# A change to a kernel

A Trainium2 kernel in raw Bass. Each change is traced through the code before it is run; then its result is given, and at the end why.

## The inputs

From the reference program:

~~~python
kernel_name = 'mk_gnn_ffn_d1_gnn_r32_b158f8'
~~~

The reference program's inputs, by name, type and shape:

~~~text
x: float32 [3125, 256]
src: int32 [50000]
dst: int32 [50000]
edge_weight: float32 [50000]
L0_gnn_w_nbr: float32 [256, 256]
L0_gnn_w_own: float32 [256, 256]
L0_gnn_bias: float32 [256]
L0_ffn_Wr: float32 [256, 8]
L0_ffn_br: float32 [8]
L0_ffn_ln_g: float32 [8, 256]
L0_ffn_ln_b: float32 [8, 256]
L0_ffn_W1: float32 [8, 256, 1024]
L0_ffn_b1: float32 [8, 1024]
L0_ffn_W2: float32 [8, 1024, 256]
L0_ffn_b2: float32 [8, 256]
~~~

## The kernel

This version passes the check below. Parts that the changes do not touch are left out, as marked.

~~~python
from contextlib import ExitStack
import concourse.bass as bass
from concourse import mybir
P = 128
F32 = mybir.dt.float32
I32 = mybir.dt.int32
U32 = mybir.dt.uint32
ALU = mybir.AluOpType
ACT = mybir.ActivationFunctionType
AX = mybir.AxisListType
ds = bass.ds
FRONT = 32
CG = 8
RING = 3
EPS = 1e-5
BUCKET = 4096
EDGES_A_ROW = 16
ROOT_SEED = float(0x5F3759DF - (3 << 23) - (1 << 31))
def gnn_moe(nc, x, src_t, dst_t, wgt_t, w_nbr, w_own, bias, Wr, br, W1x, W2, out):
    D = x.shape[1]
    NROW = x.shape[0]
    NT = NROW // P
    N = 3125
    NCH = src_t.shape[1]
    NG = NCH // CG
    E = br.shape[0]
    H = W2.shape[1] // E // D * P
    KD, KH = D // P, H // P
    WX = W1x.shape[1]
    AT_B1, AT_G, AT_B, AT_B2 = KD * H, KD * H + KH, KD * H + KH + KD, KD * H + KH + 2 * KD
    ROW = D + 2
    TG = 5
    NTG = NT // TG
    BY_ACT = 4
    SLOTS = RING * CG
    Q = 4
    NQ = SLOTS // Q
    LEAD = 3
    SOON = LEAD + 3
    THIRD = NT - 5
    FIRST = 2 * (NT - 1 - LEAD) + 1
    EARLY = FIRST + 4
    SURE = -(-2 * N // P)
    LEFT = E * (P - 1)
    MT = EARLY + (LEFT + 2 * P + LEFT) // P
    TRASH = NROW
    PAD_AT = E * BUCKET
    NW, NX, NY = 3, 4, 4
    LATE = [FIRST - 7, FIRST - 5]
    TAIL = [FIRST - 3, LATE[0], FIRST - 2, FIRST - 1, LATE[1]]
    ADDS = [a for a in range(FIRST - 3) if a not in LATE] + TAIL + list(range(FIRST, MT))
    assert NG == 2 * NT - 1 and KD == 2 and NT == TG * NTG and WX == AT_B2 + D and NTG * TG * D <= NW * WX
    assert FRONT + N <= NROW and NROW + P <= BUCKET and EARLY <= SURE and MT > SURE
    def added(a):
        return ADDS.index(a) + 1
    def tiles_of(i):
        if i < LEAD:
            return []
        return list(range(2 * (i - LEAD) + (i > THIRD), 2 * (i + 1 - LEAD) + (i >= THIRD)))
    def enough(a):
        return min((a if a <= 2 * (THIRD - LEAD) + 1 else a - 1) // 2 + LEAD - 2, NT - 1)
    ctx = ExitStack()
    with ctx:
        def sb(name, cols, dt=F32, parts=P):
            return ctx.enter_context(nc.sbuf_tensor(name, [parts, cols], dt))
        def bank(name, n=1):
            return ctx.enter_context(nc.psum_tensor(name, [P, n, 512], F32))
        def sem(name):
            return ctx.enter_context(nc.semaphore(name))
        tab = nc.dram_tensor("tab", [NROW, D], F32).ap()
        sums = nc.dram_tensor("sums", [NROW, D], F32).ap()
        buckets = nc.dram_tensor("buckets", [PAD_AT + 2 * P, ROW], F32).ap()
        w2_sb = sb("w2_sb", E * KH * D)
        wx = sb("wx", NW * WX)
        xg_stage = [wx[:, k * TG * D:(k + 1) * TG * D] for k in range(NTG)]
        G = sb("G", SLOTS * D)
        S = sb("S", SLOTS * P)
        xs = sb("xs", NT * D)
        hid_t = sb("hid_t", 2 * KH * P)
        dst_row, inside = hid_t[:, 0:NCH], hid_t[:, NCH:2 * NCH]
        dst_sb = sb("dst_sb", NCH, I32)
        idx = sb("idx", NCH, I32)
# ... lines 83 to 86 left out
        own_place, own_place_i = sb("own_place", 2), sb("own_place_i", 2, I32)
        wnbr_sb, wown_sb = sb("wnbr_sb", KD * D), sb("wown_sb", KD * D)
        ident, iota_f, ones, lower = sb("ident", P), sb("iota_f", P), sb("ones", P), sb("lower", P)
        bias_sb, br_sb, wr_sb = sb("bias_sb", D), sb("br_sb", E), sb("wr_sb", KD * E)
        node_id = sb("node_id", NT)
        iota_e, bucket_at, bucket_key = sb("iota_e", 2 * E), sb("bucket_at", E), sb("bucket_key", E)
# ... lines 93 to 102 left out
        rstd, nmr_x = sb("rstd", NT), sb("nmr_x", NT)
        own_t, xn_t = sb("own_t", KD * P), sb("xn_t", 2 * D)
        agg = sb("agg", 3 * KD * P)
        agg_v = agg[:, :].rearrange("p (s k n) -> p s k n", s=3, k=KD)
        st1, mv1, st2, mv2 = sb("st1", 6), sb("mv1", 2), sb("st2", 6), sb("mv2", 2)
        vs, root = sb("vs", 2 * 4), sb("root", 2 * 8)
        nmr = sb("nmr", 1)
        z, z_t = sb("z", D), sb("z_t", KD * P)
        zrow = sb("zrow", 2 * 2 * ROW)
        zrow_v = zrow[:, :].rearrange("p (b k c) -> p b k c", b=2, k=2)
        lg, m8, i8, i_f = sb("lg", E), sb("m8", 8), sb("i8", 8, U32), sb("i_f", 2)
        masks, both = sb("masks", 2 * 2 * E), sb("both", 2 * E)
        so_far = sb("so_far", (NT + 1) * E)
        gap, th = sb("gap", 1), sb("th", 1)
        place, placed, place_f = sb("place", E), sb("placed", 2 * E), sb("place_f", 2)
        place_i = sb("place_i", 2 * 2, I32)
        waiting, key, most, hot, at_e, at_f = (
            sb("waiting", E), sb("key", E), sb("most", 1), sb("hot_e", E), sb("at_e", E), sb("at_f", 1))
        fresh_i, fresh, is_new = sb("fresh_i", 1, I32), sb("fresh", 1), sb("is_new", MT)
        tile_row, tile_e, tile_used = sb("tile_row", MT, I32), sb("tile_e", MT, I32), sb("tile_used", MT, I32)
        xe, xe_t = sb("xe", NX * ROW), sb("xe_t", 2 * KD * P)
        y, y_idx = sb("y", NY * D), sb("y_idx", MT, I32)
        ps_agg = bank("ps_agg", 2)
        ps_h = bank("ps_h", 2)
        ps_t = bank("ps_t")
        ps_o = bank("ps_o")
        ps_x = bank("ps_x")
        ps_z = bank("ps_z")
        ps_l, ps_r = ps_x[:, 0, D:D + E], ps_x[:, 0, D + 16:D + 16 + 2 * E]
        x_in = [sem(f"x_in{g}") for g in range(NTG)]
        idx_in, raw_stat, raw_std, raw_scale, raw_ready, r_again = (
            sem("idx_in"), sem("raw_stat"), sem("raw_std"), sem("raw_scale"), sem("raw_ready"), sem("r_again"))
        edges_in, wgt_in, small_in, w2_in = sem("edges_in"), sem("wgt_in"), sem("small_in"), sem("w2_in")
        consts_ready, pool_step, dve_step = sem("consts_ready"), sem("pool_step"), sem("dve_step")
        var_ready, std_ready, rstd_ready = sem("var_ready"), sem("std_ready"), sem("rstd_ready")
        xn_by_act, xn_by_dve = sem("xn_by_act"), sem("xn_by_dve")
        xn_out = sem("xn_out")
        idx_ready, edge_tables, bad_summed, bad_ready = (
            sem("idx_ready"), sem("edge_tables"), sem("bad_summed"), sem("bad_ready"))
        r_gathered = [sem(f"r_gathered{k}") for k in range(CG)]
        r_staged, r_s, r_done, r_added, r_clear, r_out, r_tab = (
            sem("r_staged"), sem("r_s"), sem("r_done"), sem("r_added"), sem("r_clear"), sem("r_out"), sem("r_tab"))
        carried = sem("carried")
        gathered = [sem(f"gathered{k}") for k in range(NQ)]
        s_ready, group_done, group_added = sem("s_ready"), sem("group_done"), sem("group_added")
        own_ready, own_tr, own_copied, nbr_done, x1_ready, x1_out = (
            sem("own_ready"), sem("own_tr"), sem("own_copied"), sem("nbr_done"), sem("x1_ready"), sem("x1_out"))
        z_ready, z_tr, z_copied, zn_scale, zn_ready = (
            sem("z_ready"), sem("z_tr"), sem("z_copied"), sem("zn_scale"), sem("zn_ready"))
        logit_done, logit_taken, masks_ready, gap_ready, th_ready = (
            sem("logit_done"), sem("logit_taken"), sem("masks_ready"), sem("gap_ready"), sem("th_ready"))
        rank_done, rank_taken, place_ready, in_bucket = (
            sem("rank_done"), sem("rank_taken"), sem("place_ready"), sem("in_bucket"))
        tile_ready, pads_ready, pads_out = sem("tile_ready"), sem("pads_ready"), sem("pads_out")
        trash_out = sem("trash_out")
        w_in = [sem(f"w_in{k}") for k in range(NW)]
        xe_in = [sem(f"xe_in{k}") for k in range(NX)]
        m_tr, m_xt, m_h, m_g, m_o, m_yb, m_y, m_sum = (
            sem("m_tr"), sem("m_xt"), sem("m_h"), sem("m_g"), sem("m_o"), sem("m_yb"), sem("m_y"), sem("m_sum"))
        x_v = x.rearrange("(g t p) d -> g p t d", g=NTG, p=P)
        xn_v = tab.rearrange("(g t p) d -> g p t d", g=NTG, p=P)
        def outputs_of(a):
            if a in LATE:
                return xs[:, LATE.index(a) * D:(LATE.index(a) + 1) * D]
            return y[:, a % NY * D:(a % NY + 1) * D]
        block = ctx.enter_context(nc.Block())
        @block.sync
        def _(sp):
            sp.dma_start(idx[:, :], src_t).then_inc(idx_in, 16)
            sp.dma_start(dst_sb[:, :], dst_t).then_inc(edges_in, 16)
            for g in range(NTG):
                sp.dma_start(xs[:, g * TG * D:(g + 1) * TG * D].rearrange("p (t d) -> p t d", t=TG),
                             x_v[g]).then_inc(x_in[g], 16)
            sp.dma_start(wgt_sb[:, :], wgt_t).then_inc(wgt_in, 16)
            sp.dma_start(wnbr_sb[:, :].rearrange("p (k n) -> p k n", k=KD),
                         w_nbr.rearrange("(k p) n -> p k n", p=P)).then_inc(small_in, 16)
            sp.dma_start(wown_sb[:, :].rearrange("p (k n) -> p k n", k=KD),
                         w_own.rearrange("(k p) n -> p k n", p=P)).then_inc(small_in, 16)
            sp.dma_start(bias_sb[:, :], bias.rearrange("(a n) -> a n", a=1).to_broadcast([P, D])
# ... lines 182 to 184 left out
            sp.dma_start(wr_sb[:, :], Wr).then_inc(small_in, 16)
            for g in range(NTG):
                sp.wait_ge(xn_by_act, g + 1)
                sp.wait_ge(xn_by_dve, g + 1)
                sp.dma_start(xn_v[g], xg_stage[g].rearrange("p (t d) -> p t d", t=TG)).then_inc(xn_out, 16)
            sp.wait_ge(xn_out, 16 * NTG)
            def store(t):
                sp.wait_ge(x1_ready, t + 1)
                if t:
                    sp.wait_ge(x1_out, 16 * t)
                sp.dma_start(out[t * P:(t + 1) * P, :], xs[:, t * D:(t + 1) * D]).then_inc(x1_out, 16)
            def weights(a):
                sp.wait_ge(tile_ready, a + 1)
                e = sp.value_load(tile_e[0:1, a:a + 1], min_val=0, max_val=E - 1)
                if a >= NW:
                    sp.wait_ge(m_yb, a - NW + 1)
                sp.dma_start(wx[:, a % NW * WX:(a % NW + 1) * WX], W1x[ds(e * P, P), :]).then_inc(w_in[a % NW], 16)
            def tokens(a):
                sp.wait_ge(tile_ready, a + 1)
                r = sp.value_load(tile_row[0:1, a:a + 1], min_val=0, max_val=PAD_AT - P)
                sp.wait_ge(in_bucket, 32 * (enough(a) + 1))
                if a == 0:
                    sp.wait_ge(pads_out, 16 * E)
                if a >= NX:
                    sp.wait_ge(m_y, a - NX + 1)
                sp.dma_start(xe[:, a % NX * ROW:(a % NX + 1) * ROW], buckets[ds(r, P), :]).then_inc(xe_in[a % NX], 16)
            def out_weights(e):
                sp.dma_start(w2_sb[:, e * KH * D:(e + 1) * KH * D], W2[:, e * KH * D:(e + 1) * KH * D]
                             ).then_inc(w2_in, 16)
            def padding():
                sp.wait_ge(pool_step, 6)
                sp.wait_ge(pads_ready, 1)
                sp.dma_start(out[TRASH:TRASH + P, :], pad[:, 0:D]).then_inc(trash_out, 16)
                for e in range(E):
                    sp.dma_start(buckets[e * BUCKET:e * BUCKET + P, :], pad[:, :]).then_inc(pads_out, 16)
            for i in range(NT - 1):
                if i >= 1:
                    store(i - 1)
                if i == 0:
# ... lines 224 to 226 left out
                    padding()
                elif i == 1:
                    for e in range(E // 2, E):
                        out_weights(e)
# ... lines 231 to 246 left out
            def loads_from(a):
                sp.wait_ge(tile_ready, a + 1)
                with sp.If(sp.value_load(tile_used[0:1, a:a + 1], min_val=0, max_val=1)):
                    tokens(a)
                    weights(a)
                    if a + 1 < MT:
                        loads_from(a + 1)
# ... lines 254 to 257 left out
        def _(pool):
            for t, v in ((ident, 0.0), (lower, 1.0), (ones, 1.0), (eps_sb, EPS), (pad, 0.0), (so_far, 0.0)):
                pool.memset(t[:, :], v).then_inc(pool_step, 1)
            for k, v in enumerate((1.0, 64.0, 16.0, 4.0)):
# ... lines 262 to 264 left out
            pool.wait_ge(pool_step, 6)
            pool.affine_select(out=ident[:, :], in_=ident[:, :], compare_op=ALU.not_equal, fill=1.0, base=0,
                               pattern=[[-1, P]], channel_multiplier=1).then_inc(consts_ready, 1)
            pool.affine_select(out=lower[:, :], in_=lower[:, :], compare_op=ALU.is_ge, fill=0.0, base=-1,
                               pattern=[[1, P]], channel_multiplier=-1).then_inc(consts_ready, 1)
            def iota(to, pattern, base, by_row):
                pool.iota(to, pattern, base=base, channel_multiplier=by_row,
                          allow_small_or_imprecise_dtypes=True).then_inc(consts_ready, 1)
# ... lines 273 to 280 left out
            pool.iota(pad[:, D:D + 1], [[1, 1]], base=TRASH, channel_multiplier=1,
                      allow_small_or_imprecise_dtypes=True).then_inc(pads_ready, 1)
            def gather(to, at, done, rows=tab):
                pool.indirect_dma_start(out=to, out_offset=None, in_=rows,
                                        in_offset=bass.IndirectOffsetOnAxis(ap=at, axis=0)).then_inc(done, 16)
            pool.wait_ge(idx_ready, 1)
            for c in range(SLOTS):
                gather(G[:, c * D:(c + 1) * D], idx[:, c:c + 1], gathered[c // Q], x)
            pool.wait_ge(xn_out, 16 * NTG)
            pool.wait_ge(bad_ready, 1)
            bad = pool.value_load(bad_i[0:1, 0:1], min_val=0, max_val=1)
# ... lines 292 to 311 left out
            def gathers(g, part=slice(0, CG)):
                if g >= RING and part.start == 0:
                    pool.wait_ge(group_done, g - RING + 1)
                for c in range(g * CG, (g + 1) * CG)[part]:
                    s = c % SLOTS
                    gather(G[:, s * D:(s + 1) * D], idx[:, c:c + 1], gathered[c // Q % NQ])
            def to_buckets(t):
                pool.wait_ge(place_ready, t + 1)
                pool.wait_ge(zn_ready, t + 1)
                if t:
                    pool.wait_ge(in_bucket, 32 * t)
                b = t % 2
                for k in range(2):
                    pool.indirect_dma_start(
                        out=buckets, out_offset=bass.IndirectOffsetOnAxis(ap=place_i[:, 2 * b + k:2 * b + k + 1], axis=0),
                        in_=zrow[:, (2 * b + k) * ROW:(2 * b + k + 1) * ROW], in_offset=None).then_inc(in_bucket, 16)
            def add_rows(a):
                pool.wait_ge(m_y, a + 1)
                if added(a) > 1:
                    pool.wait_ge(m_sum, 16 * (added(a) - 1))
                pool.wait_ge(x1_out, 16 * (enough(a) + 1))
                if a == 0:
                    pool.wait_ge(trash_out, 16)
                pool.indirect_dma_start(
                    out=out, out_offset=bass.IndirectOffsetOnAxis(ap=y_idx[:, a:a + 1], axis=0),
                    in_=outputs_of(a), in_offset=None, compute_op=ALU.add).then_inc(m_sum, 16)
# ... lines 338 to 368 left out
            def adds_from(a):
                pool.wait_ge(tile_ready, a + 1)
                with pool.If(pool.value_load(tile_used[0:1, a:a + 1], min_val=0, max_val=1)):
                    add_rows(a)
                    if a + 1 < MT:
                        adds_from(a + 1)
                    pool.wait_ge(m_sum, 16 * added(a))
                    pool.sem_inc(carried, 1)
# ... lines 377 to 379 left out
        def _(dve):
            steps = [0]
            def step(ins):
                ins.then_inc(dve_step, 1)
                steps[0] += 1
                return steps[0]
            def after(n):
                dve.wait_ge(dve_step, n)
            def row_stats(g):
                dve.wait_ge(x_in[g], 16)
                o = g % 2 * TG * 6
                for t in range(TG):
                    last = dve.bn_stats(stat[:, o + t * 6:o + t * 6 + 6],
                                        xs[:, (g * TG + t) * D:(g * TG + t + 1) * D])
                after(step(last))
                for t in range(TG):
                    last = dve.bn_aggr(mv[:, 2 * (g * TG + t):2 * (g * TG + t) + 2], stat[:, o + t * 6:o + t * 6 + 6])
                last.then_inc(var_ready, 1)
# ... lines 398 to 427 left out
            for g in range(NTG):
# ... lines 429 to 435 left out
                dve.scalar_tensor_tensor(out=nmr_x[:, at], in0=mv[:, 2 * g * TG:2 * (g + 1) * TG:2], scalar=-1.0,
                                         in1=rstd[:, at], op0=ALU.mult, op1=ALU.mult).then_inc(rstd_ready, 1)
                for t in range(BY_ACT, TG):
                    c = g * TG + t
                    last = dve.tensor_scalar(xg_stage[g][:, t * D:(t + 1) * D], xs[:, c * D:(c + 1) * D],
                                             mv[:, 2 * c:2 * c + 1], rstd[:, c:c + 1], ALU.subtract, ALU.mult)
                last.then_inc(xn_by_dve, 1)
            def raw_stats(g):
                for c in range(g * CG, (g + 1) * CG):
                    if c % Q == 0:
                        dve.wait_ge(gathered[c // Q], 16 * Q)
                    last = dve.bn_stats(stat_r[:, c % CG * 6:c % CG * 6 + 6], G[:, c * D:(c + 1) * D])
                after(step(last))
                for c in range(g * CG, (g + 1) * CG):
                    last = dve.bn_aggr(mv_r[:, 2 * c:2 * c + 2], stat_r[:, c % CG * 6:c % CG * 6 + 6])
                last.then_inc(raw_stat, 1)
            def raw_scales(g):
                at = slice(g * CG, (g + 1) * CG)
                dve.wait_ge(raw_std, g + 1)
                after(step(dve.reciprocal(rstd_r[:, at], rstd_r[:, at])))
                dve.scalar_tensor_tensor(out=nmr_r[:, at], in0=mv_r[:, 2 * g * CG:2 * (g + 1) * CG:2], scalar=-1.0,
                                         in1=rstd_r[:, at], op0=ALU.mult, op1=ALU.mult).then_inc(raw_scale, 1)
            def one_hot(g, k):
                c = g * CG + k
                if g >= NG:
                    return
                s = c % SLOTS
                if k == 0 and g >= RING:
                    dve.wait_ge(group_done, g - RING + 1)
                last = dve.tensor_scalar(S[:, s * P:(s + 1) * P], iota_f[:, :], rel[:, c:c + 1], wgt_sb[:, c:c + 1],
                                         ALU.is_equal, ALU.mult)
                if k == CG - 1:
                    last.then_inc(s_ready, 1)
# ... lines 469 to 479 left out
            with dve.If(bad):
# ... lines 481 to 484 left out
                with dve.Fori(0, NT) as w:
                    with dve.Fori(0, NG) as g:
# ... lines 487 to 494 left out
                        dve.wait_ge(r_added, w * NG + g + 1)
                        dve.tensor_tensor(acc, acc, ps_x[:, 0, 0:D], ALU.add).then_inc(r_added, 1)
                    dve.wait_ge(r_out, 16 * w + 16)
                    dve.sem_inc(carried, 1)
# ... lines 499 to 524 left out
            def add_group(g):
                t, odd = g // 2, g % 2
                dve.wait_ge(group_done, g + 1)
                if g:
                    dve.wait_ge(group_added, g)
                if odd and t >= 2:
                    dve.wait_ge(nbr_done, t - 1)
                half = P // 2
                ps = ps_agg[:, odd, 0:KD * P].rearrange("p (k n) -> p k n", k=KD)
                old = agg_v[:, t % 3, :, odd * half:(odd + 1) * half]
                new = agg_v[:, (t + odd) % 3, :, (1 - odd) * half:(2 - odd) * half]
                if g:
                    dve.tensor_tensor(old, old, ps[:, :, 0:half], ALU.add)
                else:
                    dve.tensor_copy(old, ps[:, :, 0:half])
                dve.tensor_copy(new, ps[:, :, half:P]).then_inc(group_added, 1)
            def inverse_root(var, k, n, hots):
# ... lines 542 to 553 left out
                for j in range(3):
                    one_hot(hots, 3 + j)
                    after(n)
                    n = step(dve.tensor_scalar(r[:, 4:5], r[:, j + 1:j + 2], r[:, j + 1:j + 2], v[:, j + 1:j + 2],
                                               ALU.mult, ALU.mult))
                    after(n)
                    to = r[:, j + 2:j + 3] if j < 2 else r[:, 5:6]
                    n = step(dve.scalar_tensor_tensor(out=to, in0=r[:, 4:5], scalar=-3.0, in1=r[:, j + 1:j + 2],
                                                      op0=ALU.add, op1=ALU.mult))
                return r[:, 5:6], n
            def with_bias(t):
                dve.wait_ge(own_ready, t + 1)
                return step(dve.tensor_tensor(xs[:, t * D:(t + 1) * D], xs[:, t * D:(t + 1) * D], bias_sb[:, :], ALU.add))
            def x1_and_z(t, n):
                at = xs[:, t * D:(t + 1) * D]
                after(n)
                dve.wait_ge(nbr_done, t + 1)
                dve.tensor_tensor(at, at, ps_x[:, 0, 0:D], ALU.add).then_inc(x1_ready, 1)
                dve.wait_ge(x1_ready, t + 1)
                after(step(dve.bn_stats(st1[:, :], at)))
                n = step(dve.bn_aggr(mv1[:, :], st1[:, :]))
                rs, n = inverse_root(mv1[:, 1:2], 0, n, NG)
                after(n)
                if t:
                    dve.wait_ge(z_tr, t)
                    dve.wait_ge(zn_ready, t)
                dve.tensor_scalar(z[:, :], at, mv1[:, 0:1], rs, ALU.subtract, ALU.mult).then_inc(z_ready, 1)
            def zn_scale_of(t, hots):
                dve.wait_ge(z_ready, t + 1)
                n = step(dve.bn_stats(st2[:, :], z[:, :]))
                one_hot(hots, 0)
                after(n)
                n = step(dve.bn_aggr(mv2[:, :], st2[:, :]))
                rs, n = inverse_root(mv2[:, 1:2], 1, n, hots)
                one_hot(hots, 6)
                one_hot(hots, 7)
                after(n)
                dve.scalar_tensor_tensor(out=nmr[:, :], in0=mv2[:, 0:1], scalar=-1.0, in1=rs, op0=ALU.mult, op1=ALU.mult
                                         ).then_inc(zn_scale, 1)
# ... lines 593 to 648 left out
            def next_tile(a):
                n = step(dve.tensor_tensor(key[:, :], waiting[:, :], next_row[:, :], ALU.subtract))
                after(n)
                n = step(dve.tensor_reduce(most[:, :], key[:, :], AX.X, ALU.max))
                after(n)
                m = step(dve.tensor_scalar(fresh_i[:, :], most[:, :], float(P), None, ALU.min))
                n = step(dve.tensor_scalar(hot[:, :], key[:, :], most[:, :], None, ALU.is_equal))
                if a >= SURE:
                    dve.tensor_scalar(tile_used[0:1, a:a + 1], most[0:1, :], 1.0, None, ALU.is_ge)
                after(m)
                m = step(dve.tensor_copy(fresh[:, :], fresh_i[:, :]))
                after(n)
                n = step(dve.tensor_tensor(at_e[:, :], hot[:, :], next_row[:, :], ALU.mult))
                after(m)
                m = step(dve.scalar_tensor_tensor(out=next_row[:, :], in0=hot[:, :], scalar=fresh[:, :],
                                                  in1=next_row[:, :], op0=ALU.mult, op1=ALU.add))
                after(n)
                n = step(dve.tensor_reduce(at_f[:, :], at_e[:, :], AX.X, ALU.add))
                dve.tensor_scalar(is_new[:, a:a + 1], pid[:, :], fresh[:, :], float(P), ALU.add, ALU.is_ge)
                after(n)
                n = step(dve.tensor_scalar(tile_row[0:1, a:a + 1], at_f[0:1, :], fresh[0:1, :], float(-P),
                                           ALU.add, ALU.add))
                after(n)
                dve.tensor_scalar(tile_e[0:1, a:a + 1], tile_row[0:1, a:a + 1], 12, None, ALU.arith_shift_right
                                  ).then_inc(tile_ready, 1)
                after(m)
            def rows_back(a):
                w = a % NW
                at, back = outputs_of(a), xe[:, a % NX * ROW:(a % NX + 1) * ROW]
                dve.wait_ge(m_o, a + 1)
                if a in LATE:
                    dve.wait_ge(x1_out, 16 * (LATE.index(a) + 1))
                elif a >= NY and a - NY not in LATE:
                    dve.wait_ge(m_sum, 16 * added(a - NY))
                dve.tensor_tensor(at, ps_o[:, 0, 0:D], wx[:, w * WX + AT_B2:(w + 1) * WX], ALU.add).then_inc(m_yb, 1)
                dve.tensor_copy(y_idx[:, a:a + 1], back[:, D:D + 1])
                dve.wait_ge(m_yb, a + 1)
                dve.tensor_scalar(at, at, back[:, D + 1:D + 2], is_new[:, a:a + 1], ALU.mult, ALU.mult).then_inc(m_y, 1)
            for i in range(NT - 1):
                now = tiles_of(i)
                soon = i < SOON
                if soon:
                    if i >= 1:
                        route(i - 1, NG)
                        zn_scale_of(i - 1, NG)
                else:
                    zn_scale_of(i - 1, 2 * i + 2)
                    add_group(2 * i)
                    route(i - 1, 2 * i + 3)
                last = tiles_of(i - 1)[-1:]
                if last and not soon:
                    rows_back(last[0])
                if i >= 1:
                    places(i - 1)
                    for a in tiles_of(i + 1):
                        next_tile(a)
                if last and soon:
                    rows_back(last[0])
                if soon:
                    add_group(2 * i)
                    for g in range(2 * i + 2 if i else 3, 2 * i + 4):
                        for k in range(CG):
                            one_hot(g, k)
                add_group(2 * i + 1)
                if now:
                    rows_back(now[0])
                x1_and_z(i, with_bias(i))
                for a in now[1:-1]:
                    rows_back(a)
            zn_scale_of(NT - 2, NG)
            route(NT - 2, NG)
            places(NT - 2)
            add_group(NG - 1)
# ... lines 722 to 731 left out
            for a in range(FIRST + 1, SURE):
                rows_back(a)
                for b in range(EARLY + 4 + 3 * (a - FIRST - 1), min(EARLY + 7 + 3 * (a - FIRST - 1), MT)):
                    next_tile(b)
            def backs_from(a):
                dve.wait_ge(tile_ready, a + 1)
                with dve.If(dve.value_load(tile_used[0:1, a:a + 1], min_val=0, max_val=1)):
                    rows_back(a)
                    if a + 1 < MT:
                        backs_from(a + 1)
            backs_from(SURE)
        @block.scalar
        def _(act):
            act.wait_ge(pool_step, 6)
            act.activation(vs[:, 0:1], eps_sb[:, :], ACT.Sqrt)
            def std(g):
                act.wait_ge(var_ready, g + 1)
                v = mv[:, 2 * g * TG:2 * (g + 1) * TG]
                act.activation(rstd[:, g * TG:(g + 1) * TG], v[:, 1:2 * TG:2], ACT.Sqrt, bias=eps_sb[:, :]
                               ).then_inc(std_ready, 1)
            std(0)
            for g in range(NTG):
                if g + 1 < NTG:
                    std(g + 1)
                act.wait_ge(rstd_ready, g + 1)
                for t in range(BY_ACT):
                    c = g * TG + t
                    last = act.activation(xg_stage[g][:, t * D:(t + 1) * D], xs[:, c * D:(c + 1) * D],
                                          ACT.Identity, bias=nmr_x[:, c:c + 1], scale=rstd[:, c:c + 1])
                last.then_inc(xn_by_act, 1)
            def own_rows(t):
                if t >= 2:
                    act.wait_ge(own_tr, t - 1)
                act.activation(xn_t[:, t % 2 * D:(t % 2 + 1) * D], xs[:, t * D:(t + 1) * D], ACT.Identity,
                               bias=nmr_x[:, t:t + 1], scale=rstd[:, t:t + 1]).then_inc(own_ready, 1)
            def own_copy(t):
                act.wait_ge(own_tr, t + 1)
                if t:
                    act.wait_ge(nbr_done, t)
                act.activation(own_t[:, :], ps_z[:, 0, 0:KD * P], ACT.Copy).then_inc(own_copied, 1)
            def z_copy(t):
                act.wait_ge(z_tr, t + 1)
                if t:
                    act.wait_ge(logit_done, t)
                act.activation(z_t[:, :], ps_z[:, 0, KD * P:2 * KD * P], ACT.Copy).then_inc(z_copied, 1)
            def zn_of(t):
                act.wait_ge(zn_scale, t + 1)
                if t >= 2:
                    act.wait_ge(in_bucket, 32 * (t - 1))
                for k in range(2):
                    last = act.activation(zrow_v[:, t % 2, k, 0:D], z[:, :], ACT.Identity, bias=nmr[:, :],
                                          scale=root[:, 8 + 5:8 + 6])
                last.then_inc(zn_ready, 1)
            def share(t):
                act.wait_ge(gap_ready, t + 1)
                if t:
                    act.wait_ge(place_ready, t)
                act.activation(th[:, :], gap[:, :], ACT.Tanh, scale=0.5).then_inc(th_ready, 1)
            def scaled(a):
                w, k = a % NW, a % 2
                act.wait_ge(m_tr, a + 1)
                act.wait_ge(w_in[w], 16 * (a // NW + 1))
                if a >= 2:
                    act.wait_ge(m_h, 2 * (a - 1))
                for d in range(KD):
                    last = act.activation(xe_t[:, (k * KD + d) * P:(k * KD + d + 1) * P], ps_t[:, 0, d * P:(d + 1) * P],
                                          ACT.Identity, bias=wx[:, w * WX + AT_B + d:w * WX + AT_B + d + 1],
                                          scale=wx[:, w * WX + AT_G + d:w * WX + AT_G + d + 1])
                last.then_inc(m_xt, 1)
            def gelu(a):
                w, k = a % NW, a % 2
                if a >= 2:
                    act.wait_ge(m_o, a - 1)
                for j in range(KH):
                    if j % 4 == 0:
                        act.wait_ge(m_h, 2 * a + j // 4 + 1)
                    act.activation(hid_t[:, (k * KH + j) * P:(k * KH + j + 1) * P],
                                   ps_h[:, j // 4, j % 4 * P:(j % 4 + 1) * P], ACT.Gelu,
                                   bias=wx[:, w * WX + AT_B1 + j:w * WX + AT_B1 + j + 1]).then_inc(m_g, 1)
            for g in range(RING):
                act.wait_ge(raw_stat, g + 1)
# ... lines 813 to 818 left out
                    last = act.activation(G[:, c * D:(c + 1) * D], G[:, c * D:(c + 1) * D], ACT.Identity,
                                          bias=nmr_r[:, c:c + 1], scale=rstd_r[:, c:c + 1])
                last.then_inc(raw_ready, 1)
                if g == 0:
                    own_copy(0)
            act.activation(th[:, :], eps_sb[:, :], ACT.Gelu)
            own_rows(1)
            for i in range(NT - 1):
                now = tiles_of(i)
                if i >= 1:
                    z_copy(i - 1)
                if 1 <= i < SOON:
                    share(i - 1)
                if i == LEAD:
                    scaled(now[0])
                if 1 <= i < SOON:
                    zn_of(i - 1)
                if i > LEAD:
                    scaled(now[0])
                if i >= SOON:
                    zn_of(i - 1)
                    share(i - 1)
                for a in now[0:1]:
                    gelu(a)
                if i >= 1:
                    own_copy(i)
                    own_rows(i + 1)
                for a in now[1:]:
                    scaled(a)
                    gelu(a)
            z_copy(NT - 2)
            own_copy(NT - 1)
            zn_of(NT - 2)
            share(NT - 2)
            scaled(FIRST)
            gelu(FIRST)
            z_copy(NT - 1)
# ... lines 856 to 862 left out
            def hidden_from(a):
                act.wait_ge(tile_ready, a + 1)
                with act.If(act.value_load(tile_used[0:1, a:a + 1], min_val=0, max_val=1)):
                    scaled(a)
                    gelu(a)
                    if a + 1 < MT:
                        hidden_from(a + 1)
            hidden_from(SURE)
        @block.tensor
        def _(pe):
            pe.wait_ge(edge_tables, 1)
            pe.wait_ge(pool_step, 6)
            pe.wait_ge(consts_ready, 16)
            pe.matmul(ps_x[:, 0, 0:1], ones[:, :], n_bad[:, 1:2], start=True, stop=True).then_inc(bad_summed, 1)
            def own_transpose(t):
                pe.wait_ge(own_ready, t + 1)
                if t:
                    pe.wait_ge(z_copied, t)
                for d in range(KD):
                    last = pe.transpose(ps_z[:, 0, d * P:(d + 1) * P],
                                        xn_t[:, t % 2 * D + d * P:t % 2 * D + (d + 1) * P], ident[:, :])
                last.then_inc(own_tr, 1)
            own_transpose(0)
            pe.wait_ge(small_in, 5 * 16)
            pe.wait_ge(bad_ready, 1)
            bad = pe.value_load(bad_i[0:1, 0:1], min_val=0, max_val=1)
            with pe.If(bad):
                pe.sem_inc(r_done, 1)
                with pe.Fori(0, NT) as w:
                    with pe.Fori(0, NG) as g:
                        for k in range(CG):
                            pe.wait_ge(r_gathered[k], w * (16 * NG) + g * 16 + 16)
                            if k == 0:
                                pe.wait_ge(r_s, w * NG + g + 1)
                                pe.wait_ge(r_added, w * NG + g + 1)
                            last = pe.matmul(ps_x[:, 0, 0:D], S[:, k * P:(k + 1) * P], G[:, k * D:(k + 1) * D],
                                             start=(k == 0), stop=(k == CG - 1))
                        last.then_inc(r_done, 1)
# ... lines 901 to 904 left out
            def group(g, part=range(CG)):
                for k in part:
                    c = g * CG + k
                    s = c % SLOTS
                    if g < RING:
                        pe.wait_ge(raw_ready, g + 1)
                    elif c % Q == 0:
                        pe.wait_ge(gathered[c // Q % NQ], 16 * Q * (c // SLOTS + 1))
                    if k == 0:
                        pe.wait_ge(s_ready, g + 1)
                        if g >= 2:
                            pe.wait_ge(group_added, g - 1)
                    for d in range(KD):
                        last = pe.matmul(ps_agg[:, g % 2, d * P:(d + 1) * P], G[:, s * D + d * P:s * D + (d + 1) * P],
                                         S[:, s * P:(s + 1) * P], start=(k == 0 and d == 0),
                                         stop=(k == CG - 1), skip_group_check=True)
                if CG - 1 in part:
                    last.then_inc(group_done, 1)
            def products(t, ranked):
                pe.wait_ge(own_copied, t + 1)
                if t:
                    pe.wait_ge(x1_ready, t)
                    pe.wait_ge(rank_taken, ranked)
                for d in range(KD):
                    pe.matmul(ps_x[:, 0, 0:D], own_t[:, d * P:(d + 1) * P], wown_sb[:, d * D:(d + 1) * D],
                              start=(d == 0), stop=False)
                pe.wait_ge(group_added, min(2 * t + 2, NG))
                for d in range(KD):
                    last = pe.matmul(ps_x[:, 0, 0:D], agg_v[:, t % 3, d, :], wnbr_sb[:, d * D:(d + 1) * D],
                                     start=False, stop=(d == KD - 1))
                last.then_inc(nbr_done, 1)
            def z_transpose(t):
                pe.wait_ge(z_ready, t + 1)
                pe.wait_ge(own_copied, t + 1)
                for d in range(KD):
                    last = pe.transpose(ps_z[:, 0, (KD + d) * P:(KD + d + 1) * P], z[:, d * P:(d + 1) * P], ident[:, :])
                last.then_inc(z_tr, 1)
            def logits(t):
                pe.wait_ge(z_copied, t + 1)
                if t:
                    pe.wait_ge(masks_ready, t)
                    pe.wait_ge(rank_taken, t)
                for d in range(KD):
                    last = pe.matmul(ps_l, z_t[:, d * P:(d + 1) * P], wr_sb[:, d * E:(d + 1) * E],
                                     start=(d == 0), stop=(d == KD - 1))
                last.then_inc(logit_done, 1)
            def ranks(t):
                pe.wait_ge(masks_ready, t + 1)
                if t:
                    pe.wait_ge(rank_taken, t)
                pe.matmul(ps_r, ones[:, :], so_far[:, t * E:(t + 2) * E], start=True, stop=False)
                pe.matmul(ps_r[:, 0:E], lower[:, :], both[:, t % 2 * E:(t % 2 + 1) * E], start=False, stop=True
                          ).then_inc(rank_done, 1)
            def rows_t(a):
                k = a % NX
                pe.wait_ge(xe_in[k], 16 * (a // NX + 1))
                if a:
                    pe.wait_ge(m_xt, a)
                for d in range(KD):
                    last = pe.transpose(ps_t[:, 0, d * P:(d + 1) * P], xe[:, k * ROW + d * P:k * ROW + (d + 1) * P],
                                        ident[:, :])
                last.then_inc(m_tr, 1)
            def layer1(a):
                w, k = a % NW, a % 2
                pe.wait_ge(w_in[w], 16 * (a // NW + 1))
                pe.wait_ge(m_xt, a + 1)
                for j in range(KH):
                    if a and j % 4 == 0:
                        pe.wait_ge(m_g, KH * (a - 1) + j + 4)
                    for d in range(KD):
                        at = w * WX + d * H + j * P
                        last = pe.matmul(ps_h[:, j // 4, j % 4 * P:(j % 4 + 1) * P], wx[:, at:at + P],
                                         xe_t[:, (k * KD + d) * P:(k * KD + d + 1) * P],
                                         start=(d == 0), stop=(d == KD - 1))
                    if j % 4 == 3:
                        last.then_inc(m_h, 1)
            def layer2(a):
                k = a % 2
                pe.wait_ge(tile_ready, a + 1)
                e = pe.value_load(tile_e[0:1, a:a + 1], min_val=0, max_val=E - 1)
                if a:
                    pe.wait_ge(m_yb, a)
                else:
                    pe.wait_ge(w2_in, 16 * E)
                for j in range(KH):
                    pe.wait_ge(m_g, KH * a + j + 1)
                    last = pe.matmul(ps_o[:, 0, 0:D], hid_t[:, (k * KH + j) * P:(k * KH + j + 1) * P],
                                     w2_sb[:, ds(e * (KH * D) + j * D, D)], start=(j == 0), stop=(j == KH - 1))
                last.then_inc(m_o, 1)
            for i in range(NT - 1):
                now, before = tiles_of(i), tiles_of(i - 1)
                group(2 * i, range(CG // 2))
                if i >= 1:
                    z_transpose(i - 1)
                if 1 <= i < SOON:
                    logits(i - 1)
                    group(2 * i, range(CG // 2, CG))
                else:
                    group(2 * i, range(CG // 2, CG))
                    if i >= 1:
                        logits(i - 1)
                if 1 <= i < SOON:
                    ranks(i - 1)
                if now:
                    rows_t(now[0])
                if before:
                    layer2(before[-1])
                if i >= SOON:
                    ranks(i - 1)
                if now:
                    layer1(now[0])
                if i >= 1:
                    own_transpose(i)
                if now:
                    rows_t(now[1])
                group(2 * i + 1)
                if now:
                    layer2(now[0])
                products(i, i)
                if now:
                    layer1(now[1])
                for a in now[2:]:
                    rows_t(a)
# ... lines 1028 to 1049 left out
            def used(a):
                pe.wait_ge(tile_ready, a + 1)
                return pe.value_load(tile_used[0:1, a:a + 1], min_val=0, max_val=1)
            with pe.If(used(SURE)):
                rows_t(SURE)
            layer2(SURE - 1)
            def layers_from(a):
                with pe.If(used(a)):
                    layer1(a)
                    if a + 1 < MT:
                        with pe.If(used(a + 1)):
                            rows_t(a + 1)
                    layer2(a)
                    if a + 1 < MT:
                        layers_from(a + 1)
            layers_from(SURE)
def kernel(x, src, dst, edge_weight, L0_gnn_w_nbr, L0_gnn_w_own, L0_gnn_bias, L0_ffn_Wr, L0_ffn_br, L0_ffn_ln_g,
# ... lines 1067 to 1074 left out
    def chunks(v, mode="constant"):
        return np.ascontiguousarray(np.pad(np.asarray(v), (0, edges - len(v)), mode=mode).reshape(-1, P).T)
    def columns(v):
        return np.asarray(v).reshape(experts, -1, P).transpose(0, 2, 1)
    arrays = {
        "x": np.pad(np.asarray(x), ((FRONT, rows - n - FRONT), (0, 0))),
# ... lines 1081 to 1090 left out
    }
    nc = bacc.Bacc("TRN2", target_bir_lowering=False, num_devices=1)
    args = [nc.dram_tensor(k, v.shape, mybir.dt.from_np(v.dtype), kind="ExternalInput").ap()
            for k, v in arrays.items()]
    out = nc.dram_tensor("out", (rows + P, d), F32, kind="ExternalOutput").ap()
    gnn_moe(nc, *args, out)
    r = run_bass_kernel_spmd(nc, [arrays], core_ids=[0])
    return r.results[0]["out"][FRONT:FRONT + n]
~~~

## The check

Each version is built for the chip and then run in the instruction-level simulator with its race detector on. The run must end, and the outputs must be finite and agree with the reference within bounds. A version can fail by a data race, a semaphore race, a deadlock, NaN or inf, wrong values, a read of memory that it has not written, or a refusal by the build. The simulator fills memory that was never written with NaN and refuses most reads of bytes that still belong to an earlier tile.

## Change 1, to the kernel above

~~~diff
--- before.py
+++ after.py
@@ -46,6 +46,8 @@
     TRASH = NROW
     PAD_AT = E * BUCKET
     NW, NX, NY = 3, 4, 4
+    NA = 6
+    OWN = NT - NA
     LATE = [FIRST - 7, FIRST - 5]
     TAIL = [FIRST - 3, LATE[0], FIRST - 2, FIRST - 1, LATE[1]]
     ADDS = [a for a in range(FIRST - 3) if a not in LATE] + TAIL + list(range(FIRST, MT))
@@ -122,6 +124,7 @@
         tile_row, tile_e, tile_used = sb("tile_row", MT, I32), sb("tile_e", MT, I32), sb("tile_used", MT, I32)
         xe, xe_t = sb("xe", NX * ROW), sb("xe_t", 2 * KD * P)
         y, y_idx = sb("y", NY * D), sb("y_idx", MT, I32)
+        ahead_t = hid_t[:, 0:NA * KD * P]
         ps_agg = bank("ps_agg", 2)
         ps_h = bank("ps_h", 2)
         ps_t = bank("ps_t")
@@ -147,6 +150,8 @@
         s_ready, group_done, group_added = sem("s_ready"), sem("group_done"), sem("group_added")
         own_ready, own_tr, own_copied, nbr_done, x1_ready, x1_out = (
             sem("own_ready"), sem("own_tr"), sem("own_copied"), sem("nbr_done"), sem("x1_ready"), sem("x1_out"))
+        ahead_tr, ahead_copied, ahead_done, ahead_added = (
+            sem("ahead_tr"), sem("ahead_copied"), sem("ahead_done"), sem("ahead_added"))
         z_ready, z_tr, z_copied, zn_scale, zn_ready = (
             sem("z_ready"), sem("z_tr"), sem("z_copied"), sem("zn_scale"), sem("zn_ready"))
         logit_done, logit_taken, masks_ready, gap_ready, th_ready = (
@@ -159,6 +164,8 @@
         xe_in = [sem(f"xe_in{k}") for k in range(NX)]
         m_tr, m_xt, m_h, m_g, m_o, m_yb, m_y, m_sum = (
             sem("m_tr"), sem("m_xt"), sem("m_h"), sem("m_g"), sem("m_o"), sem("m_yb"), sem("m_y"), sem("m_sum"))
+        def ahead_of(n):
+            return ps_h[:, n // 2, n % 2 * D:(n % 2 + 1) * D] if n < 4 else ps_o[:, 0, (n - 4) * D:(n - 3) * D]
         x_v = x.rearrange("(g t p) d -> g p t d", g=NTG, p=P)
         xn_v = tab.rearrange("(g t p) d -> g p t d", g=NTG, p=P)
         def outputs_of(a):
@@ -198,6 +205,8 @@
                 e = sp.value_load(tile_e[0:1, a:a + 1], min_val=0, max_val=E - 1)
                 if a >= NW:
                     sp.wait_ge(m_yb, a - NW + 1)
+                elif (a + 1) * WX > OWN * D:
+                    sp.wait_ge(ahead_tr, NA)
                 sp.dma_start(wx[:, a % NW * WX:(a % NW + 1) * WX], W1x[ds(e * P, P), :]).then_inc(w_in[a % NW], 16)
             def tokens(a):
                 sp.wait_ge(tile_ready, a + 1)
@@ -561,8 +570,15 @@
                     n = step(dve.scalar_tensor_tensor(out=to, in0=r[:, 4:5], scalar=-3.0, in1=r[:, j + 1:j + 2],
                                                       op0=ALU.add, op1=ALU.mult))
                 return r[:, 5:6], n
+            def ahead_add(n):
+                at = xs[:, (OWN + n) * D:(OWN + n + 1) * D]
+                dve.wait_ge(ahead_done, n + 1)
+                dve.tensor_tensor(at, at, ahead_of(n), ALU.add).then_inc(ahead_added, 1)
             def with_bias(t):
-                dve.wait_ge(own_ready, t + 1)
+                if t < OWN:
+                    dve.wait_ge(own_ready, t + 1)
+                else:
+                    dve.wait_ge(ahead_added, t - OWN + 1)
                 return step(dve.tensor_tensor(xs[:, t * D:(t + 1) * D], xs[:, t * D:(t + 1) * D], bias_sb[:, :], ALU.add))
             def x1_and_z(t, n):
                 at = xs[:, t * D:(t + 1) * D]
@@ -704,11 +720,17 @@
                         next_tile(a)
                 if last and soon:
                     rows_back(last[0])
+                if i == 3:
+                    ahead_add(4)
+                    ahead_add(5)
                 if soon:
                     add_group(2 * i)
                     for g in range(2 * i + 2 if i else 3, 2 * i + 4):
                         for k in range(CG):
                             one_hot(g, k)
+                if i == 2:
+                    for n in range(4):
+                        ahead_add(n)
                 add_group(2 * i + 1)
                 if now:
                     rows_back(now[0])
@@ -759,12 +781,20 @@
                     last = act.activation(xg_stage[g][:, t * D:(t + 1) * D], xs[:, c * D:(c + 1) * D],
                                           ACT.Identity, bias=nmr_x[:, c:c + 1], scale=rstd[:, c:c + 1])
                 last.then_inc(xn_by_act, 1)
+            def ahead_copy(n):
+                act.wait_ge(ahead_tr, n + 1)
+                act.activation(ahead_t[:, n * KD * P:(n + 1) * KD * P], ps_t[:, 0, n % 2 * D:(n % 2 + 1) * D], ACT.Copy
+                               ).then_inc(ahead_copied, 1)
             def own_rows(t):
+                if t >= OWN:
+                    return
                 if t >= 2:
                     act.wait_ge(own_tr, t - 1)
                 act.activation(xn_t[:, t % 2 * D:(t % 2 + 1) * D], xs[:, t * D:(t + 1) * D], ACT.Identity,
                                bias=nmr_x[:, t:t + 1], scale=rstd[:, t:t + 1]).then_inc(own_ready, 1)
             def own_copy(t):
+                if t >= OWN:
+                    return
                 act.wait_ge(own_tr, t + 1)
                 if t:
                     act.wait_ge(nbr_done, t)
@@ -825,6 +855,12 @@
             own_rows(1)
             for i in range(NT - 1):
                 now = tiles_of(i)
+                if i == 1:
+                    ahead_copy(0)
+                elif i == 2:
+                    ahead_copy(2)
+                elif i == 3:
+                    ahead_copy(5)
                 if i >= 1:
                     z_copy(i - 1)
                 if 1 <= i < SOON:
@@ -843,6 +879,11 @@
                 if i >= 1:
                     own_copy(i)
                     own_rows(i + 1)
+                if i == 1:
+                    ahead_copy(1)
+                elif i == 2:
+                    ahead_copy(3)
+                    ahead_copy(4)
                 for a in now[1:]:
                     scaled(a)
                     gelu(a)
@@ -874,7 +915,27 @@
             pe.wait_ge(pool_step, 6)
             pe.wait_ge(consts_ready, 16)
             pe.matmul(ps_x[:, 0, 0:1], ones[:, :], n_bad[:, 1:2], start=True, stop=True).then_inc(bad_summed, 1)
+            def ahead(n):
+                if n:
+                    pe.wait_ge(ahead_copied, n)
+                    for d in range(KD):
+                        at = ((n - 1) * KD + d) * P
+                        last = pe.matmul(ahead_of(n - 1), ahead_t[:, at:at + P], wown_sb[:, d * D:(d + 1) * D],
+                                         start=(d == 0), stop=(d == KD - 1))
+                    last.then_inc(ahead_done, 1)
+                if n < NA:
+                    pe.wait_ge(xn_by_act, NTG)
+                    pe.wait_ge(xn_by_dve, NTG)
+                    if n >= 2:
+                        pe.wait_ge(ahead_copied, n - 1)
+                    for d in range(KD):
+                        at = (OWN + n) * D + d * P
+                        last = pe.transpose(ps_t[:, 0, n % 2 * D + d * P:n % 2 * D + (d + 1) * P], wx[:, at:at + P],
+                                            ident[:, :])
+                    last.then_inc(ahead_tr, 1)
             def own_transpose(t):
+                if t >= OWN:
+                    return
                 pe.wait_ge(own_ready, t + 1)
                 if t:
                     pe.wait_ge(z_copied, t)
@@ -921,21 +982,27 @@
                 if CG - 1 in part:
                     last.then_inc(group_done, 1)
             def products(t, ranked):
-                pe.wait_ge(own_copied, t + 1)
+                if t < OWN:
+                    pe.wait_ge(own_copied, t + 1)
                 if t:
                     pe.wait_ge(x1_ready, t)
                     pe.wait_ge(rank_taken, ranked)
-                for d in range(KD):
-                    pe.matmul(ps_x[:, 0, 0:D], own_t[:, d * P:(d + 1) * P], wown_sb[:, d * D:(d + 1) * D],
-                              start=(d == 0), stop=False)
+                if t < OWN:
+                    for d in range(KD):
+                        pe.matmul(ps_x[:, 0, 0:D], own_t[:, d * P:(d + 1) * P], wown_sb[:, d * D:(d + 1) * D],
+                                  start=(d == 0), stop=False)
+                if t == 1:
+                    ahead(1)
                 pe.wait_ge(group_added, min(2 * t + 2, NG))
                 for d in range(KD):
                     last = pe.matmul(ps_x[:, 0, 0:D], agg_v[:, t % 3, d, :], wnbr_sb[:, d * D:(d + 1) * D],
-                                     start=False, stop=(d == KD - 1))
+                                     start=(t >= OWN and d == 0), stop=(d == KD - 1))
                 last.then_inc(nbr_done, 1)
             def z_transpose(t):
                 pe.wait_ge(z_ready, t + 1)
-                pe.wait_ge(own_copied, t + 1)
+                pe.wait_ge(own_copied, min(t + 1, OWN))
+                if t > OWN:
+                    pe.wait_ge(z_copied, t)
                 for d in range(KD):
                     last = pe.transpose(ps_z[:, 0, (KD + d) * P:(KD + d + 1) * P], z[:, d * P:(d + 1) * P], ident[:, :])
                 last.then_inc(z_tr, 1)
@@ -960,12 +1027,16 @@
                 pe.wait_ge(xe_in[k], 16 * (a // NX + 1))
                 if a:
                     pe.wait_ge(m_xt, a)
+                else:
+                    pe.wait_ge(ahead_copied, NA)
                 for d in range(KD):
                     last = pe.transpose(ps_t[:, 0, d * P:(d + 1) * P], xe[:, k * ROW + d * P:k * ROW + (d + 1) * P],
                                         ident[:, :])
                 last.then_inc(m_tr, 1)
             def layer1(a):
                 w, k = a % NW, a % 2
+                if a == 0:
+                    pe.wait_ge(ahead_added, 4)
                 pe.wait_ge(w_in[w], 16 * (a // NW + 1))
                 pe.wait_ge(m_xt, a + 1)
                 for j in range(KH):
@@ -986,6 +1057,7 @@
                     pe.wait_ge(m_yb, a)
                 else:
                     pe.wait_ge(w2_in, 16 * E)
+                    pe.wait_ge(ahead_added, NA)
                 for j in range(KH):
                     pe.wait_ge(m_g, KH * a + j + 1)
                     last = pe.matmul(ps_o[:, 0, 0:D], hid_t[:, (k * KH + j) * P:(k * KH + j + 1) * P],
@@ -994,6 +1066,12 @@
             for i in range(NT - 1):
                 now, before = tiles_of(i), tiles_of(i - 1)
                 group(2 * i, range(CG // 2))
+                if i == 1:
+                    ahead(0)
+                elif i == 2:
+                    ahead(2)
+                elif i == 3:
+                    ahead(5)
                 if i >= 1:
                     z_transpose(i - 1)
                 if 1 <= i < SOON:
@@ -1007,6 +1085,8 @@
                     ranks(i - 1)
                 if now:
                     rows_t(now[0])
+                if i == LEAD:
+                    ahead(NA)
                 if before:
                     layer2(before[-1])
                 if i >= SOON:
@@ -1015,6 +1095,9 @@
                     layer1(now[0])
                 if i >= 1:
                     own_transpose(i)
+                if i == 2:
+                    ahead(3)
+                    ahead(4)
                 if now:
                     rows_t(now[1])
                 group(2 * i + 1)
~~~

### Trace

1. The hunks in order.
 - Constants: `NA = 6`, `OWN = NT - NA`.
 - `ahead_t` aliases `hid_t[:, 0:NA*KD*P]`; four semaphores `ahead_tr/copied/done/added`.
 - `ahead_of(n)`: halves of the two `ps_h` banks for n 0..3, halves of `ps_o` for n 4, 5.
 - sync `weights`: new wait on `ahead_tr`.
 - vector: `ahead_add`, `with_bias` switches semaphore at OWN, calls at i 2 and 3.
 - scalar: `ahead_copy` from `ps_t`, returns in `own_rows`/`own_copy`, calls at i 1..3.
 - tensor: `ahead(n)`, return in `own_transpose`, altered `products` and `z_transpose`, extra waits in `rows_t(0)`, `layer1(0)`, `layer2(0)`, calls at i 1..3.

2. Sizes. N = 3125, FRONT = 32 and NT = 5*NTG suggest NT = 25, NG = 49, OWN = 19. KD = 2 gives D = 256. `ps_h` having two banks of four 128-wide blocks gives KH = 8, H = 1024. WX = 2048+8+4+256 = 2316. `hid_t` has 2048 columns and `ahead_t` takes 1536, so it fits. `ahead_of` halves are 256 fp32 each, two to a 2 KiB bank.

3. Is the normalized x still in `wx` when transposed? Tile 19+n lies at columns (19+n)*256, that is 4864..6399, inside weight slot 2 (4632..6947). `weights(0)` and `weights(1)` end at 2316 and 4632. `weights(2)` has 6948 > 4864 and waits `ahead_tr` 6. The producers are covered by `xn_by_act` and `xn_by_dve` NTG. Both directions hold.

4. Does `ahead_t` meet `dst_row`/`inside` (columns 0..783)? The first `ahead_copy(0)` follows `ahead_tr` 1, issued by PE after `edge_tables` and after `s_ready` 3. The code producing `rel` is left out, so that point rests on those signals. On the other side, `gelu(0)` writes columns 0..1023 after `m_h` 1, and `layer1(0)` waits `ahead_added` 4, so parts 0..3 are consumed. `gelu(1)` writes 1024..2047 after `m_h` 3 from `layer1(1)`, issued after `ahead(6)`; the Trainium skill (TensorE page) states that matmuls complete in program order. Closed.

5. Counts, i = 1: `ahead(0)` sets tr 1; `ahead_copy(0)` sets copied 1; `products(1)` runs `ahead(1)`, done 1, tr 2; `ahead_copy(1)` sets copied 2. i = 2: `ahead(2)` gives done 2, tr 3; `ahead_copy(2)` gives copied 3; `ahead(3)` gives done 3, tr 4; copy 3 gives copied 4; `ahead(4)` gives done 4, tr 5; copy 4 gives copied 5. i = 3: `ahead(5)` gives done 5, tr 6; copy 5 gives copied 6; `ahead(6)` gives done 6. No wait points forward on its own engine.

6. Can the vector wait in `ahead_add(5)` at i = 3 lock up? It needs `ahead(6)`, which follows `rows_t(0)`, which needs `xe_in`. `tokens(0)` needs `tile_ready` 1 (i = 2), the pads, and `in_bucket` 64, from `place_ready` 2 and `zn_ready` 2, also produced by i = 2. PE has finished group 6 by then. Nothing in this printed chain needs later vector work; the issue place on sync and pool is left out.

7. `ps_t`: `ahead(n)` begins with `pe.wait_ge(ahead_copied, n)`, so every earlier scalar read of the bank is over before transpose n. `rows_t(0)` waits `ahead_copied` 6. Clean at bank level.

8. Removed `own_transpose` waits: `z_transpose(19)` no longer follows an `own_transpose(19)` that waited `z_copied` 19, and `t > OWN` is false at 19. However `logits(18)` at i = 19 waits `z_copied` 19 and precedes `z_transpose(19)` on PE. For later t the new line covers it as well. `products(t >= 19)` starts its group with `start=(t >= OWN and d == 0)`; the accumulation is correct, and `x1_ready`/`rank_taken` still guard `ps_x`.

9. Values: `ahead_add` puts own x W_own into `xs` of tiles 19..24 before `with_bias`. The scalar reads of those `xs` columns precede through `xn_by_act`. `with_bias(19)` waits `ahead_added` 1. Sums match the former ones up to rounding order. The second `start=True` in a bank clears only bits, and the first group is already complete, so its data stay.

10. Bank access of `ps_h` bank 0: parts 0 and 1. Vector reads part 0 at i = 2 after `add_group(4)`, which waits `group_done` 5. Group 4's second half is issued behind `ahead(2)`, which wrote part 1. All writes to bank 0 are therefore over.

11. Bank 1: parts 2 and 3. `ahead(3)` writes part 2 and raises `ahead_done` to 3. `ahead(4)` then waits only `ahead_copied` 4 and writes part 3 to the same bank on the same partitions. `ahead_add(2)` waits `dve.wait_ge(ahead_done, n + 1)` = 3 and reads the bank. Does anything make `ahead(4)` wait for that read, or the read wait for done 4? `group_done` 5 is issued before `ahead(3)`. `ahead_copied` 4 comes from scalar, whose chain holds `own_tr`, `nbr_done` 2, `gap_ready` 2 and `zn_scale` 2, none behind `ahead_add(2)`. The pair is unordered.

12. `ps_o`: `ahead(5)` writes part 4, done 5. `ahead_add(4)` reads after done 5. `ahead(6)` writes part 5 in the same bank after `rows_t(0)`, with `ahead_copied` 6. `ahead_added` is not waited for there; the `ranks(2)` handshake lies before `ahead_add(4)`. This is unordered too.

13. Is the column split enough? The Trainium skill (PSUM page) says a TensorE write and a VectorE read on one bank and quadrant at once collide even at disjoint columns. Elsewhere the kernel guards whole banks: `layer1` waits `m_g` for all four blocks, and `products` waits `rank_taken` although `ps_r` has other columns. In practice vector reaches `ahead_add(2)` after 16 one-hots, so the overlap may not occur in time; only an ordering-based check is certain to see it.

14. Weighing: counts, aliasing and values close. The unclosed places are `ahead_add(2)` against `ahead(4)` in `ps_h` bank 1, met first, and `ahead_add(4)` against `ahead(6)` in `ps_o`. The forecast is a PSUM bank conflict reported as a race. A pass remains possible if the detector compares bytes or actual overlap only.

Verdict before the run: it fails with a data race (chance of passing: 42 in 100).

### Result

The version failed with a data race.

~~~text
PsumBankConflict: PSUM bank conflict (core 0): DVE READ(ps_h) and the earlier PE WRITE(ps_h) both use PSUM bank 3, partitions 0-31, and nothing orders them: the earlier instruction is PE instruction #123 and engine DVE is only synchronized with PE instructions through #119.
Prior Instruction I-11790 :  PE Matmult out=[dt.float32@ps_h_set+768:[[1024, 128], [1, 256]]] in=[dt.float32@wown_sb_set+256:[[512, 128], [1, 256]], dt.float32@hid_t_set+896:[[2048, 128], [1, 128]]] start_tensor_calc=False stop_tensor_calc=True tile_size=(128, 128) tile_position=(0, 0)  update:S[ahead_done]++1
Current Instruction I-5544 : DVE TensorTensor wait:S[ahead_done]>=3 out=[dt.float32@xs_set+5376:[[6400, 128], [1, 256]]] in=[dt.float32@xs_set+5376:[[6400, 128], [1, 256]], dt.float32@ps_h_set+512:[[1024, 128], [1, 256]]] op=AluOpType.add  update:S[ahead_added]++1
~~~

## Trying a fix

Step 11 found this: instruction #123 is the last matmul of `ahead(4)`, writing part 3 at `ps_h` offset 768, while `ahead_add(2)` waits only `ahead_done` 3 and reads offset 512. Step 12 names the same slip in `ps_o`. Each read needs its bank's last write.

~~~diff
--- before.py
+++ after.py
@@ -573,5 +573,5 @@
             def ahead_add(n):
                 at = xs[:, (OWN + n) * D:(OWN + n + 1) * D]
-                dve.wait_ge(ahead_done, n + 1)
+                dve.wait_ge(ahead_done, n // 2 * 2 + 2)
                 dve.tensor_tensor(at, at, ahead_of(n), ALU.add).then_inc(ahead_added, 1)
             def with_bias(t):
~~~

The waits become 2, 2, 4, 4, 6, 6, so both parts of a bank are written before either is read. Later writes to `ps_h` and `ps_o` wait on `ahead_added`. `ahead(4)` needs nothing behind `ahead_add(2)`, and `ahead_add(5)` already waited for 6 at the same place, so a deadlock is unlikely. The remaining risk is a fault in left-out lines or one hidden by the first stop. Chance of passing: 86 in 100.

The patched version passed the check.

The pass confirms that the vector reads are ordered enough for the race detector; the patched version was not run on a chip. The patch cures the fault. It rules out the overlap of `ahead_add(2)` with the matmuls of `ahead(4)` and of `ahead_add(4)` with those of `ahead(6)`; the transposes of `ahead(4)`, which write `ps_t`, may still run beside the read. For n = 0 the larger count adds nothing, since `group_done` 5 already covers part 1. The `ps_o` half was not run alone, so it rests on the printed code.

## Why change 1 failed

The rule that decides the case is on the Trainium skill's PSUM page: two engines on one bank and quadrant collide even when their columns differ, so the order has to be kept by bank and quadrant, not by column.

Before the change, `ps_h` and `ps_o` held products of the expert layers, and `layer1` and `layer2` waited for the earlier reads of the whole bank through `m_g` and `m_yb`.

On a chip, actual overlap would raise `PSUM_COLLISION` and could give wrong read data. Whether the timing overlaps is not run.

The trace in hindsight. Step 11 decided it, and step 13 supplied the bank rule. The result settles that the checker counts by bank and not by column. The pair of step 12, `ahead_add(4)` against `ahead(6)` in `ps_o`, is not in the message. It stands by the printed code, and the patched version lacks it because n = 4 waits for 6. Steps 4 and 6 leaned on left-out lines for `rel` and for the issue place on sync and pool. The patched version shows only that the simulator met no fault there.

To carry over. When two results are packed into one PSUM bank on the same quadrants and another engine reads the first, check that its wait covers the write of the second too, or that the second write waits for the read.
